# A change to a kernel

A Trainium2 kernel in raw Bass. Each change is traced through the code before it is run; then its result is given, and at the end why.

## The inputs

From the reference program:

~~~python
kernel_name = 'mk_cond_resid_d2_seqx_r2_b2dd2d'
~~~

The reference program's inputs, by name, type and shape:

~~~text
x: float32 [2, 2048, 512]
cond_1024: float32 [2, 512]
L0_cond_router_w: float32 [8, 512]
L0_cond_router_t_w: float32 [8, 512]
L0_cond_router_bias: float32 [8]
L0_cond_sw1: float32 [1024, 512]
L0_cond_sw3: float32 [1024, 512]
L0_cond_sw2: float32 [512, 1024]
L0_cond_rw1: float32 [8, 256, 512]
L0_cond_rw2: float32 [8, 512, 256]
L1_cond_W_z: float32 [512, 512]
L1_cond_U_z: float32 [512, 512]
L1_cond_C_z: float32 [512, 512]
L1_cond_b_z: float32 [512]
L1_cond_W_r: float32 [512, 512]
L1_cond_U_r: float32 [512, 512]
L1_cond_C_r: float32 [512, 512]
L1_cond_b_r: float32 [512]
L1_cond_W: float32 [512, 512]
L1_cond_U: float32 [512, 512]
L1_cond_C: float32 [512, 512]
L1_cond_b: float32 [512]
~~~

## The kernel

This version passes the check below. Parts that the changes do not touch are left out, as marked.

~~~python
from contextlib import ExitStack
import concourse.bass as bass
from concourse import mybir
ALU = mybir.AluOpType
ACT = mybir.ActivationFunctionType
AX = mybir.AxisListType
F32 = mybir.dt.float32
F32R = mybir.dt.float32r
F16 = mybir.dt.float16
BF16 = mybir.dt.bfloat16
I32 = mybir.dt.int32
P = 128
D = 512
KD = D // P
B = 2
T = 2048
TILE = 512
TILES = B * T // TILE
TT = TILE // P
BLOCKS = B * T // P
E = 8
HS = 1024
HR = 256
TOP_K = 2
EPS = 1e-9
SCALE = 1.0 / 3.0
PARTS = 3
NONE = -3.0e38
CH = 128
# ... lines 30 to 39 stand in the diff
    pass
def constants(nc, ctx, g):
    sb = lambda n, s, d: ctx.enter_context(nc.sbuf_tensor(n, s, d))
    g.ident = sb("ident", [P, P], F32)
    g.ident_b = sb("ident_b", [P, P], BF16)
    g.ones = sb("ones", [P, P], F32)
# ... lines 46 to 65 left out
def tokens(nc, g, x, cond, router_w, router_t_w, router_bias, ahead):
    with ExitStack() as ctx:
        sb = lambda n, s, d=F32: ctx.enter_context(nc.sbuf_tensor(n, s, d))
        ps = lambda n, s, d=F32: ctx.enter_context(nc.psum_tensor(n, s, d))
        sem = lambda n: ctx.enter_context(nc.semaphore(n))
# ... lines 71 to 77 left out
        score, chosen, replaced, mask, kept, gate, rest, top, find = [sb(n, [P, BLOCKS, E]) for n in (
            "score", "chosen", "replaced", "mask", "kept", "gate", "rest", "top", "find")]
# ... lines 80 to 92 left out
        gates_turned, gates_kept, step = sem("gates_turned"), sem("gates_kept"), sem("route_step")
        x_v = x.rearrange("b (i a p) d -> (b i) p a d", a=TT, p=P)
        half_tiles = TILES // 2
        scores_p = small_t[:, :, :, :].rearrange("p a b c -> p (a b c)")
        with nc.Block() as block:
# ... lines 98 to 117 left out
            def _(pe):
                pe.wait_ge(small_loaded, 64)
                for w, n in ((0, E), (1, E), (2, B)):
                    for k in range(KD):
                        last = nc.tensor.transpose(small_t[:, w, k, 0:n], small[0:n, w, k * P:(k + 1) * P],
# ... lines 123 to 125 left out
                for k in range(KD):
                    last = nc.tensor.matmul(logits_p[0][:, 0:B], router_t[:, k, 1, :], g.cond_t[:, k, :],
# ... lines 128 to 130 left out
                with pe.Fori(0, half_tiles) as pair:
                    for q in range(2):
                        tile = 2 * pair + q
                        pe.wait_ge(x_loaded[q], 16 * (pair + 1))
                        for a in range(TT):
# ... lines 136 to 139 left out
                            for k in range(KD):
                                last = nc.tensor.transpose(turned[a][:, k, :], x_rows[q][:, a, k * P:(k + 1) * P],
# ... lines 142 to 146 left out
                        for k in range(KD):
                            last = nc.tensor.matmul(logits_p[q][:], router_t[:, k, 0, :], x_cols[q][:, k, :],
# ... lines 149 to 151 left out
                for i in range(BLOCKS):
                    last = nc.tensor.transpose(turned[0][:, :, :].rearrange("p k q -> p (k q)")[:, i * E:(i + 1) * E],
# ... lines 154 to 156 left out
                for i in range(BLOCKS // 8):
                    if i >= 1:
                        pe.wait_ge(gates_kept, i)
                    for a in range(8):
                        last = nc.tensor.transpose(
# ... lines 162 to 180 left out
            def _(dve):
# ... lines 182 to 230 left out
                for q in range(PARTS):
                    last = nc.vector.tensor_copy(parts[:, :, q, :], left[q][:])
# ... lines 233 to 241 left out
RAW = 16
# ... lines 243 to 245 left out
def turned_weights(nc, g, raw, views, loaded, hi, lo, tag):
    with ExitStack() as ctx:
        sem = lambda n: ctx.enter_context(nc.semaphore(n + tag))
        banks = 8
        blocks = [ctx.enter_context(nc.psum_tensor(f"blocks{q}{tag}", [P, 4 * P], F32)) for q in range(banks)]
        turned, hi_done, lo_done = sem("raw_turned"), sem("hi_done"), sem("lo_done")
        units = range(len(views))
        with nc.Block() as block:
# ... lines 254 to 259 left out
            def _(pe):
                for u in units:
# ... lines 262 to 265 left out
                    for k in range(4):
                        last = nc.tensor.transpose(blocks[u % banks][:, k * P:(k + 1) * P], raw[:, u % RAW, k, :],
# ... lines 268 to 281 left out
def experts(nc, g, hi, lo, plain, blocks, gated, ahead, tag):
    with ExitStack() as ctx:
        sb = lambda n, s, d=F32: ctx.enter_context(nc.sbuf_tensor(n + tag, s, d))
        ps = lambda n, s, d=F32: ctx.enter_context(nc.psum_tensor(n + tag, s, d))
        sem = lambda n: ctx.enter_context(nc.semaphore(n + tag))
# ... lines 287 to 306 left out
        with nc.Block() as block:
# ... lines 308 to 322 left out
            def _(pe):
                pe.sem_inc(hid_used, 2)
                def product(to, slots, columns, first=True, last=True):
                    for k, (slot, col) in enumerate(slots):
# ... lines 327 to 330 left out
                        ins = nc.tensor.matmul(to, a_lo, b_hi, start=False, stop=last and k == len(slots) - 1)
                    return ins
                x_at = lambda k: (x_hi[:, k, :], x_lo[:, k, :])
                def down(i, j):
# ... lines 335 to 337 left out
                    for m in range(KD):
                        ins = product(out[m][:], [(down0 + j, m * P)],
# ... lines 340 to 343 left out
                with pe.Fori(0, TILES) as i:
                    pe.wait_ge(x_split, i + 1)
                    for j in range(blocks):
                        product(up[j % 2][:], [(j, k * P) for k in range(KD)], x_at).then_inc(up_done, 1)
                        if gated:
                            product(factor[j % 2][:], [(blocks + j, k * P) for k in range(KD)], x_at
# ... lines 350 to 359 left out
            def _(act):
                def split(i):
                    act.wait_ge(x_loaded, 16 * (i + 1))
                    for k in range(KD):
                        nc.scalar.activation(x_hi[:, k, :], x_cols[:, k, :], ACT.Copy).then_inc(x_hi_done, 1)
                nc.scalar.activation(table_in[:], g.ones[:, 0:1], ACT.Silu if gated else ACT.Gelu)
                split(0)
                with act.Fori(0, TILES) as i:
# ... lines 368 to 374 left out
            def _(dve):
                dve.sem_inc(out_kept, KD)
                def split(i):
                    for k in range(KD):
                        dve.wait_ge(x_hi_done, KD * i + k + 1)
                        ins = nc.vector.tensor_tensor(x_lo[:, k, :], x_cols[:, k, :], x_hi[:, k, :].bitcast(F32),
                                                      ALU.subtract)
                    ins.then_inc(x_split, 1)
                split(0)
                with dve.Fori(0, TILES) as i:
                    for j in range(blocks):
# ... lines 386 to 390 left out
                        nc.vector.tensor_tensor(hidden[j % 2], bent[j % 2], factor[j // per % 2][:], ALU.mult
# ... lines 392 to 399 left out
                    for m in range(KD):
# ... lines 401 to 404 left out
                        nc.vector.scalar_tensor_tensor(base[:, m, :], out[m][:], SCALE, base[:, m, :],
                                                       ALU.mult, ALU.add).then_inc(out_kept, 1)
def input_shares(nc, g, weights, steps, conds, biases):
    with ExitStack() as ctx:
        sem = lambda n: ctx.enter_context(nc.semaphore("in_" + n))
        sb = lambda n, s, d=F32: ctx.enter_context(nc.sbuf_tensor("in_" + n, s, d))
        ps = lambda n, s: ctx.enter_context(nc.psum_tensor("in_" + n, s, F32))
        w_raw = [sb(f"w{c}", [P, KD, D]) for c in range(3)]
        u_raw = w_raw
        bias, rows_sb = sb("bias", [1, 3, D]), sb("rows_sb", [B, 3, D])
        x1, table_in = sb("x1", [P, KD, TILE]), sb("table_in", [P, 1])
        x_hi, x_lo = [[sb(f"x_{n}{q}", [P, KD, TILE], F32R) for q in range(2)] for n in ("hi", "lo")]
# ... lines 417 to 423 stand in the diff
        w_loaded, u_loaded, c_loaded = sem("w_loaded"), sem("u_loaded"), sem("c_loaded")
        hi_done, rest_done = sem("hi_done"), sem("rest_done")
        rows_done, rows_kept = sem("rows_done"), sem("rows_kept")
        x1_loaded, x_hi_done, x_split = sem("x1_loaded"), sem("x_hi_done"), sem("x_split")
        sum_done = sem("sum_done")
# ... lines 429 to 431 left out
        cleared, gain_done = sem("cleared"), sem("gain_done")
# ... lines 433 to 436 left out
        with nc.Block() as block:
            @block.sync
            def _(sp):
# ... lines 440 to 450 left out
                with sp.Fori(0, TILES) as i:
                    sp.wait_ge(x_split, i + 1)
                    sp.dma_start(x1[:], g.x1_t[(i + 1) % TILES]).then_inc(x1_loaded, 16)
# ... lines 454 to 459 left out
                    sp.dma_start(g.guess[i].rearrange("q p a k t -> p q (a k t)"), guess[:].rearrange("p q a k t -> p q (a k t)")
                                 ).then_inc(guess_stored, 16)
                sp.wait_ge(stored, 3 * 16 * (TILES + 1))
                sp.wait_ge(guess_stored, 16 * (TILES + 1))
                sp.wait_ge(x1_loaded, 16 * (TILES + 1))
            @block.tensor
            def _(pe):
# ... lines 467 to 475 left out
                for c, m in blocks:
                    last = nc.tensor.transpose(cols[:, c, m, :], rows_sb[:, c, m * P:(m + 1) * P], g.ident[0:B, 0:B])
                last.then_inc(rows_done, 1)
                pe.wait_ge(rest_done, 3)
                with pe.Fori(0, TILES // 2) as pair:
                    for q in range(2):
                        i = 2 * pair + q
                        pe.wait_ge(x_split, i + 1)
                        for n, (c, m) in enumerate(blocks):
                            pe.wait_ge(kept_a if n % 2 == 0 else kept_v, each * i + n // 2 + 1)
                            to, cut = bank[n % banks][:], slice(m * P, (m + 1) * P)
                            for k in range(KD):
                                nc.tensor.matmul(to, g.w_hi[:, c, k, cut], x_hi[q][:, k, :], start=k == 0, stop=False)
                                nc.tensor.matmul(to, g.w_hi[:, c, k, cut], x_lo[q][:, k, :], start=False, stop=False)
                                last = nc.tensor.matmul(to, g.w_lo[:, c, k, cut], x_hi[q][:, k, :], start=False,
                                                        stop=k == KD - 1)
                            last.then_inc(sum_done, 1)
            @block.scalar
            def _(act):
                act.sem_inc(kept_a, 3)
                act.sem_inc(gates_done, 3)
                nc.scalar.activation(table_in[:], g.ones[:, 0:1], ACT.Sigmoid)
                act.wait_ge(w_loaded, 3 * 16)
                for c in range(3):
                    nc.scalar.activation(g.w_hi[:, c, :, :], w_raw[c][:], ACT.Copy).then_inc(hi_done, 1)
                def split(i, q):
                    act.wait_ge(x1_loaded, 16 * (i + 1))
                    nc.scalar.activation(x_hi[q][:], x1[:], ACT.Copy).then_inc(x_hi_done, 1)
                split(0, 0)
                act.wait_ge(rows_kept, 4)
                for b in range(B):
                    with act.Fori(b * TILES // 4, (b + 1) * TILES // 4) as pair:
                        for q in range(2):
                            i = 2 * pair + q
                            for n, (c, m) in enumerate(blocks):
# ... lines 511 to 516 left out
                                nc.scalar.activation(shares[:, :, c, m, :], bank[n % banks][:], ACT.Identity,
# ... lines 518 to 520 left out
                                if n == 2 * KD:
# ... lines 522 to 524 left out
                                    nc.scalar.activation(z0[:], shares[:, :, Z], ACT.Sigmoid).then_inc(gates_done, 1)
                                    nc.scalar.activation(guess[:, :, 0, :, 1:CH + 1], shares[:, :, Z], ACT.Sigmoid,
                                                         scale=-1.0).then_inc(gates_done, 1)
                            act.wait_ge(kept_a, each * i + 9)
                            act.wait_ge(kept_v, each * i + 9)
                            nc.scalar.activation(cand0[:], shares[:, :, C], ACT.Tanh).then_inc(gates_done, 1)
                    if b == 0:
                        act.wait_ge(u_loaded, 3 * 16)
                        for c in range(3):
                            nc.scalar.activation(g.u_hi[:, c, :, :], u_raw[c][:], ACT.Copy).then_inc(hi_done, 1)
                for c in range(3):
                    act.wait_ge(rest_done, c + 4)
                    nc.scalar.activation(g.u_lo[:, c, :, :], u_raw[c][:], ACT.Copy, scale=LOW)
# ... lines 538 to 544 stand in the diff
                                            ALU.subtract).then_inc(rest_done, 1)
                for c in range(3):
                    dve.wait_ge(rows_done, c + 1)
                    nc.vector.tensor_copy(rows_sb[:, c, :], rows[:]).then_inc(rows_kept, 1)
                def split(i, q):
                    dve.wait_ge(x_hi_done, i + 1)
# ... lines 551 to 556 left out
                for b in range(B):
                    with dve.Fori(b * TILES // 4, (b + 1) * TILES // 4) as pair:
                        for q in range(2):
                            i = 2 * pair + q
                            for n, (c, m) in enumerate(blocks):
# ... lines 562 to 567 left out
                                nc.vector.tensor_scalar(shares[:, :, c, m, :], bank[n % banks][:],
                                                        g.gate_bias[:, c, m, b:b + 1], None, ALU.add
# ... lines 570 to 573 left out
                            nc.vector.tensor_tensor(guess[:, :, 1, :, 1:CH + 1], z0[:], cand0[:], ALU.mult
                                                    ).then_inc(gain_done, 1)
                    if b == 0:
                        for c in range(3):
                            dve.wait_ge(hi_done, c + 4)
                            nc.vector.tensor_tensor(u_raw[c][:], u_raw[c][:], g.u_hi[:, c, :, :], ALU.subtract
                                                    ).then_inc(rest_done, 1)
def gru(nc, g, out):
    with ExitStack() as ctx:
# ... lines 583 to 594 stand in the diff
        y, y_rows = sb("y", flat), sb("y_rows", [P, D])
        bank = [[ctx.enter_context(nc.psum_tensor(f"gate{c}_b{b}", flat, F32)) for c in range(3)] for b in range(B)]
# ... lines 597 to 603 stand in the diff
        gain_done, h_done = sem("gain_done"), sem("h_done")
        rh_done, h_sent_done = sem("rh_done"), sem("h_sent_done")
        rh_sent_done = sem("rh_sent_done")
        h_fine_done, rh_fine_done = sem("h_fine_done"), sem("rh_fine_done")
        h_squared, rh_squared = sem("h_squared"), sem("rh_squared")
        change_done, change_squared = sem("change_done"), sem("change_squared")
        y_done, y_turn_done, y_kept = sem("y_done"), sem("y_turn_done"), sem("y_kept")
        y_stored = sem("y_stored")
        table_in = ctx.enter_context(nc.sbuf_tensor("table_warmed", [P, 1], F32))
        banks_taken, cleared = [ctx.enter_context(nc.semaphore(n)) for n in ("banks_taken", "cleared")]
        shares, guesses = [t.rearrange("i q p c k t -> (i q) p c k t") for t in (g.shares, g.guess)]
# ... lines 615 to 621 stand in the diff
                for k in range(1, TURNS):
                    turn(c, k, None)
                turn(c + 1, 0, c)
        with nc.Block() as block:
            @block.sync
            def _(sp):
                for b in streams:
                    sp.sem_inc(y_stored[b], 16)
                    sp.dma_start(share_in[b][:], shares[b * CHUNKS]).then_inc(share_loaded[b], 16)
                    sp.dma_start(guess[b][:], guesses[b * CHUNKS]).then_inc(guess_loaded[b], 16)
                with sp.Fori(0, CHUNKS // PER_TILE) as i, sp.Fori(0, PER_TILE) as q:
                    c = i * PER_TILE + q
                    after_c = (c + 1) % CHUNKS
# ... lines 635 to 641 stand in the diff
                                     [:, :, bass.ds(q * CH, CH)]).then_inc(x_add_loaded[b], 16)
                    for b in streams:
                        sp.wait_ge(y_kept[b], c + 2)
                        sp.dma_start(out[b, bass.ds(c * CH, CH), :], y_rows[b][:]).then_inc(y_stored[b], 16)
                for b in streams:
                    sp.wait_ge(y_stored[b], 16 * (CHUNKS + 1))
# ... lines 648 to 650 left out
            def _(pe):
                for b in streams:
                    pe.sem_inc(y_turn_done[b], 1)
                    for c in range(3):
                        for k in range(KD):
                            ins = nc.tensor.matmul(bank[b][c][:, k, :], g.ident[:], g.ones[:], start=k == 0,
                                                   stop=k == KD - 1, skip_group_check=True)
                ins.then_inc(banks_taken, 1)
                def add(to, weights, columns):
                    for m in range(KD):
                        for k in range(KD):
                            ins = nc.tensor.matmul(to[:, m, :], weights[:, k, m * P:(m + 1) * P], columns[:, k, :],
# ... lines 663 to 694 stand in the diff
                all_turns(pe, turn)
            @block.scalar
            def _(act):
                for b in streams:
                    act.sem_inc(h_squared[b], LATE)
                    act.sem_inc(rh_squared[b], LATE)
                    act.sem_inc(change_squared[b], 1)
                    act.sem_inc(y_kept[b], 1)
                nc.scalar.activation(table_in[:], g.ones[:, 0:1], ACT.Sigmoid)
                def seed(b, gate, c):
                    act.wait_ge(share_loaded[b], 16 * (c + 1))
                    nc.scalar.activation(bank[b][gate][:], share_in[b][:, gate], ACT.Copy).then_inc(seeded[b], 1)
# ... lines 707 to 770 stand in the diff
                    for b in streams:
                        seed(b, gate, 0)
                all_turns(act, turn)
            @block.gpsimd
            def _(pool):
# ... lines 776 to 782 stand in the diff
                            pool.wait_ge(h_step_done[b], n + 1)
                            if k == 1:
# ... lines 785 to 791 stand in the diff
                                pool.wait_ge(rh_step_done[b], n + 1)
                                if k > 1:
                                    pool.wait_ge(rh_sent_done[b], c * (TURNS - 2) + k - 1)
                                nc.gpsimd.tensor_tensor(rh_sent[b][:], (rh_head if k == 1 else rh_sent)[b][:],
                                                        rh_step[b][:], ALU.add).then_inc(rh_sent_done[b], 1)
                    if k == TURNS - 1:
                        for b in streams:
                            pool.wait_ge(h_done[b], n + 1)
                            pool.wait_ge(x_add_loaded[b], 16 * (c + 1))
                            pool.wait_ge(y_turn_done[b], c + 1)
                            nc.gpsimd.tensor_tensor(y[b][:], x_add[b][:], after(h[b]), ALU.add).then_inc(y_done[b], 1)
                            pool.wait_ge(h_sent_done[b], (TURNS - 1) * (c + 1))
                            pool.wait_ge(change_squared[b], c + 1)
                            nc.gpsimd.tensor_tensor(change[b][:], before(h[b]), h_sent[b][:], ALU.subtract
                                                    ).then_inc(change_done[b], 1)
                all_turns(pool, turn)
            @block.vector
# ... lines 809 to 852 stand in the diff
                            continue
                        if k > 0:
# ... lines 855 to 861 stand in the diff
                all_turns(dve, turn)
def all_settled(nc, g):
    with ExitStack() as ctx:
        below = ctx.enter_context(nc.sbuf_tensor("below", [P, CHECKS, B, CHUNKS], F32))
        count = ctx.enter_context(nc.sbuf_tensor("count", [P, 1], F32))
        number = ctx.enter_context(nc.psum_tensor("number", [1, 1], F32))
        compared, counted, summed = [ctx.enter_context(nc.semaphore(n)) for n in ("compared", "counted", "summed")]
        with nc.Block() as block:
            @block.vector
            def _(dve):
                for kind in range(CHECKS):
                    nc.vector.tensor_scalar(below[:, kind], g.left[:, kind], BOUNDS[kind], None, ALU.is_le
                                            ).then_inc(compared, 1)
                dve.wait_ge(compared, CHECKS)
                nc.vector.tensor_reduce(count[:], below[:].rearrange("p a b c -> p (a b c)"), AX.X, ALU.add
                                        ).then_inc(counted, 1)
                dve.wait_ge(summed, 1)
                nc.vector.tensor_scalar(g.settled[:], number[:], float(P * CHECKS * B * CHUNKS), None, ALU.is_equal)
# ... lines 880 to 883 left out
def step_by_step(nc, g, steps, out):
    with ExitStack() as ctx:
        sb = lambda n, s, d=F32: ctx.enter_context(nc.sbuf_tensor("st_" + n, s, d))
        ps = lambda n, s: ctx.enter_context(nc.psum_tensor("st_" + n, s, F32))
        sem = lambda n: ctx.enter_context(nc.semaphore("st_" + n))
        flat = [P, B, KD, CH]
        shares = g.shares.rearrange("i q p c k t -> (i q) p c k t")
        x_in = sb("x_in", flat)
        share = sb("share", [P, 3, B, KD, CH])
        states, y, y_rows = sb("states", flat), sb("y", flat), sb("y_rows", [P, B, D])
        u = [sb(f"u{c}", [P, KD, D]) for c in range(3)]
        h, rh, keep, cand = [sb(n, [P, B, KD]) for n in ("h", "rh", "keep", "cand")]
        sums, gates = sb("sums", [P, 3, B, KD]), sb("gates", [P, 2, B, KD])
        kept, gain = sb("kept", [P, B, KD]), sb("gain", [P, B, KD])
        of_h, of_rh, y_turned = ps("of_h", [P, 2, B, KD]), ps("of_rh", [P, B, KD]), ps("y_turned", [P, D])
        u_loaded, x_loaded, share_loaded = sem("u_loaded"), sem("x_loaded"), sem("share_loaded")
        h_done = sem("h_done")
        of_h_done, rz_sum, rz_done, keep_done, rh_done = [
            sem(n) for n in ("of_h_done", "rz_sum", "rz_done", "keep_done", "rh_done")]
        of_rh_done, c_sum, cand_done, parts_done = [sem(n) for n in ("of_rh_done", "c_sum", "cand_done", "parts_done")]
        state_kept, y_done, y_turn_done, y_kept, y_stored = [
            sem(n) for n in ("state_kept", "y_done", "y_turn_done", "y_kept", "y_stored")]
# ... lines 906 to 911 left out
        with nc.Block() as block:
            @block.sync
            def _(sp):
                def run():
                    sp.sem_inc(y_stored, 16 * B)
                    for c in range(3):
                        sp.dma_start(u[c][:], steps[c].rearrange("(k p) n -> p k n", p=P)).then_inc(u_loaded, 16)
                    with sp.Fori(0, CHUNKS // PER_TILE) as i, sp.Fori(0, PER_TILE) as q:
                        c = i * PER_TILE + q
                        for b in range(B):
                            sp.dma_start(share[:, :, b], shares[b * CHUNKS + c]).then_inc(share_loaded, 16)
                            sp.dma_start(x_in[:, b], g.x1_t[b * (TILES // B) + i]
                                         [:, :, bass.ds(q * CH, CH)]).then_inc(x_loaded, 16)
                        for b in range(B):
                            sp.wait_ge(y_kept, B * c + b + 1)
                            sp.dma_start(out[b, bass.ds(c * CH, CH), :], y_rows[:, b]).then_inc(y_stored, 16)
                    sp.wait_ge(y_stored, 16 * B * (CHUNKS + 1))
                where_unsettled(sp, run)
            @block.tensor
            def _(pe):
                def add(to, weights, columns):
                    for m in range(KD):
                        for k in range(KD):
                            ins = nc.tensor.matmul(to[:, :, m], weights[:, k, m * P:(m + 1) * P], columns[:, :, k],
                                                   start=k == 0, stop=k == KD - 1)
                    return ins
                def run():
                    pe.wait_ge(u_loaded, 3 * 16)
                    with pe.Fori(0, CHUNKS) as c:
                        with pe.Fori(0, CH) as t:
                            n = c * CH + t + 1
                            pe.wait_ge(h_done, n)
                            for gate in (R, Z):
                                ins = add(of_h[:, gate], u[gate], h)
                            ins.then_inc(of_h_done, 1)
                            pe.wait_ge(rh_done, n)
                            add(of_rh, u[C], rh).then_inc(of_rh_done, 1)
                        pe.wait_ge(y_done, c + 1)
                        for b in range(B):
                            if b == 1:
                                pe.wait_ge(y_kept, B * c + 1)
                            for k in range(KD):
                                ins = nc.tensor.transpose(y_turned[:, k * P:(k + 1) * P], y[:, b, k, :], g.ident[:])
                            ins.then_inc(y_turn_done, 1)
                where_unsettled(pe, run)
            @block.scalar
            def _(act):
                def run():
                    with act.Fori(0, CHUNKS) as c:
                        with act.Fori(0, CH) as t:
                            n = c * CH + t + 1
                            act.wait_ge(rz_sum, n)
                            nc.scalar.activation(gates[:], sums[:, 0:2], ACT.Sigmoid).then_inc(rz_done, 1)
                            nc.scalar.activation(keep[:], sums[:, Z], ACT.Sigmoid, scale=-1.0).then_inc(keep_done, 1)
                            act.wait_ge(c_sum, n)
                            nc.scalar.activation(cand[:], sums[:, C], ACT.Tanh).then_inc(cand_done, 1)
                        for b in range(B):
                            act.wait_ge(y_turn_done, B * c + b + 1)
                            act.wait_ge(y_stored, 16 * B * (c + 1))
                            nc.scalar.activation(y_rows[:, b], y_turned[:], ACT.Copy).then_inc(y_kept, 1)
# ... lines 972 to 976 left out
            def _(dve):
                def run():
                    nc.vector.memset(h[:], 0.0).then_inc(h_done, 1)
                    with dve.Fori(0, CHUNKS) as c:
                        with dve.Fori(0, CH) as t:
                            n = c * CH + t + 1
# ... lines 983 to 985 left out
                            for gate in (R, Z):
                                ins = nc.vector.tensor_tensor(sums[:, gate], of_h[:, gate],
                                                              share[:, gate, :, :, at].rearrange("p b k t -> p b (k t)"),
                                                              ALU.add)
                            ins.then_inc(rz_sum, 1)
                            dve.wait_ge(rz_done, n)
                            nc.vector.tensor_tensor(rh[:], gates[:, R], h[:], ALU.mult).then_inc(rh_done, 1)
                            dve.wait_ge(keep_done, n)
                            nc.vector.tensor_tensor(kept[:], keep[:], h[:], ALU.mult).then_inc(parts_done, 1)
                            dve.wait_ge(of_rh_done, n)
                            nc.vector.tensor_tensor(sums[:, C], of_rh[:],
                                                    share[:, C, :, :, at].rearrange("p b k t -> p b (k t)"), ALU.add
                                                    ).then_inc(c_sum, 1)
                            dve.wait_ge(cand_done, n)
                            nc.vector.tensor_tensor(gain[:], gates[:, Z], cand[:], ALU.mult).then_inc(parts_done, 1)
                            dve.wait_ge(parts_done, 2 * n)
                            nc.vector.tensor_tensor(h[:], kept[:], gain[:], ALU.add).then_inc(h_done, 1)
                            dve.wait_ge(h_done, n + 1)
                            nc.vector.tensor_copy(states[:, :, :, at].rearrange("p b k t -> p b (k t)"), h[:]
                                                  ).then_inc(state_kept, 1)
                        dve.wait_ge(state_kept, CH * (c + 1))
                        dve.wait_ge(x_loaded, 16 * B * (c + 1))
                        nc.vector.tensor_tensor(y[:], x_in[:], states[:], ALU.add).then_inc(y_done, 1)
                where_unsettled(dve, run)
def build(nc, x, cond, router_w, router_t_w, router_bias, sw1, sw3, sw2, rw1, rw2,
          w_z, u_z, c_z, b_z, w_r, u_r, c_r, b_r, w_c, u_c, c_c, b_c, out):
    g = Shared()
# ... lines 1013 to 1019 stand in the diff
    up = rw1.rearrange("e h d -> (e h) d")
    down = rw2.rearrange("e (k p) (j q) -> e j p k q", p=P, q=P)
    shared_units = ([rows4(sw1, j) for j in range(n_s)] + [rows4(sw3, j) for j in range(n_s)]
                    + [cols4(sw2, j) for j in range(n_s)])
    routed_units = [rows4(up, j) for j in range(n_r)] + [down[j // per, j % per] for j in range(n_r)]
    with ExitStack() as ctx:
        sb = lambda n, s, d, to=ctx: to.enter_context(nc.sbuf_tensor(n, s, d))
# ... lines 1027 to 1045 left out
        g.u_hi, g.u_lo = [sb(f"u_{s}", [P, 3, KD, D], F16) for s in ("hi", "lo")]
        g.left = sb("left", [P, CHECKS, B, CHUNKS], F32)
# ... lines 1048 to 1076 left out
~~~

## The check

Each version is built for the chip and then run in the instruction-level simulator with its race detector on. The run must end, and the outputs must be finite and agree with the reference within bounds. A version can fail by a data race, a semaphore race, a deadlock, NaN or inf, wrong values, a read of memory that it has not written, or a refusal by the build. The simulator fills memory that was never written with NaN and refuses most reads of bytes that still belong to an earlier tile. The race detector takes semaphore waits and drains, with what follows from them, as order. Queue order serves between TensorE's matmuls and transposes, except in the row-tile case below; on another engine it does not order a compute instruction's write after an earlier compute instruction's read, whatever the distance. It also counts as data races, when nothing orders them, two engines on one PSUM bank and 32-partition quadrant, reads included; two matmuls from different row tiles of one tiling mode into one bank and quadrant; and two Pool instructions in which different Q7 cores both read or both write the same 16 partitions, the cores being counted from each operand's start partition. A wait on an engine's compute instruction covers its earlier compute instructions. Most reads of SBUF or PSUM bytes last written under another tensor's name are refused, padding included.

## Change 1, to the kernel above

~~~diff
--- before.py
+++ after.py
@@ -30,10 +30,12 @@
 CHUNKS = T // CH
 PER_TILE = TILE // CH
 TURNS = 7
-FINE = 4
+COARSE = 3
+FINE = 3
 LATE = TURNS - 1 - FINE
 LOW = 2048.0
 R, Z, C = range(3)
+ROW = CH + 2
 CHECKS = 2 * LATE + 1
 BOUNDS = [KD * CH * x * x for x in [1e-3] * (2 * LATE) + [1e-6]]
 class Shared:
@@ -417,7 +419,7 @@
         shares = sb("shares", [P, PER_TILE, 3, KD, CH])
         c_raw = shares[:].rearrange("p q c k t -> p (q c k t)").rearrange("p (c k n) -> p c k n", c=3, k=KD)
         z0, cand0 = [sb(n, [P, PER_TILE, KD, CH], F16) for n in ("z0", "cand0")]
-        guess = sb("guess", [P, PER_TILE, 2, KD, CH + 1], F16)
+        guess = sb("guess", [P, PER_TILE, 2, KD, ROW], F16)
         banks = 6
         bank = [ps(f"bank{q}", [P, PER_TILE, CH]) for q in range(banks)]
         rows, cols = ps("rows", [B, D]), ps("cols", [P, 3, KD, B])
@@ -538,7 +540,8 @@
             @block.vector
             def _(dve):
                 dve.sem_inc(kept_v, 3)
-                nc.vector.memset(guess[:, :, :, :, 0:1], 0.0).then_inc(cleared, 1)
+                for column in (0, CH + 1):
+                    nc.vector.memset(guess[:, :, :, :, column:column + 1], 0.0).then_inc(cleared, 1)
                 for c in range(3):
                     dve.wait_ge(hi_done, c + 1)
                     nc.vector.tensor_tensor(g.w_lo[:, c, :, :], w_raw[c][:], g.w_hi[:, c, :, :].bitcast(F32),
@@ -583,12 +586,14 @@
         sb = lambda n, s, d=F32: [ctx.enter_context(nc.sbuf_tensor(f"{n}_b{b}", s, d)) for b in range(B)]
         sem = lambda n: [ctx.enter_context(nc.semaphore(f"{n}_b{b}")) for b in range(B)]
         flat = [P, KD, CH]
-        long = [P, KD, CH + 1]
-        share_in, guess, x_add = sb("share_in", [P, 3, KD, CH]), sb("guess_in", [P, 2, KD, CH + 1], F16), sb("x_add", flat)
-        h, keep, gain, h_guess = sb("h", long), sb("keep", long), sb("gain", long), sb("h_guess", long)
+        long = [P, KD, ROW]
+        share_in, guess, x_add = sb("share_in", [P, 3, KD, CH]), sb("guess_in", [P, 2, KD, ROW], F16), sb("x_add", flat)
+        h, keep, gain = sb("h", long), sb("keep", long), sb("gain", long)
         r, z, cand, rh = sb("r", flat), sb("z", flat), sb("cand", flat), sb("rh", flat)
         h_sent, rh_sent = sb("h_sent", flat), sb("rh_sent", flat)
-        h_head, rh_head = sb("h_head", flat, F16), sb("rh_head", flat, F16)
+        r16, z16, cand16, rh16 = [sb(n, flat, F16) for n in ("r16", "z16", "cand16", "rh16")]
+        h16, gain16 = sb("h16", long, F16), sb("gain16", long, F16)
+        h_head, rh_head = sb("h_head", long, F16), sb("rh_head", flat, F16)
         h_step, rh_step = sb("h_step", flat, F16), sb("rh_step", flat, F16)
         h_fine, rh_fine = sb("h_fine", flat, F16), sb("rh_fine", flat, F16)
         change, square = sb("change", flat), sb("square", [P, CHECKS, KD, CH])
@@ -597,7 +602,7 @@
         y_turned = [ctx.enter_context(nc.psum_tensor(f"y_turned_b{b}", [P, D], F32)) for b in range(B)]
         share_loaded, guess_loaded, x_add_loaded = sem("share_loaded"), sem("guess_loaded"), sem("x_add_loaded")
         seeded = sem("seeded")
-        start_done, h_guess_done = sem("start_done"), sem("h_guess_done")
+        start_done = sem("start_done")
         h_step_done, rh_step_done = sem("h_step_done"), sem("rh_step_done")
         r_sum, z_sum, c_sum = sem("r_sum"), sem("z_sum"), sem("c_sum")
         r_done, cand_done = sem("r_done"), sem("cand_done")
@@ -615,7 +620,6 @@
         streams = range(B)
         before = lambda t: t[:, :, 0:CH]
         after = lambda t: t[:, :, 1:CH + 1]
-        line = lambda t: t[:].rearrange("p k t -> p (k t)")
         def all_turns(eng, turn):
             turn(0, 0, None)
             with eng.Fori(0, CHUNKS) as c:
@@ -635,7 +639,7 @@
                     for b in streams:
                         sp.wait_ge(seeded[b], 3 * (c + 1))
                         sp.dma_start(share_in[b][:], shares[b * CHUNKS + after_c]).then_inc(share_loaded[b], 16)
-                        sp.wait_ge(h_guess_done[b], c + 1)
+                        sp.wait_ge(h_step_done[b], TURNS * c + 1)
                         sp.dma_start(guess[b][:], guesses[b * CHUNKS + after_c]).then_inc(guess_loaded[b], 16)
                         sp.wait_ge(y_done[b], c + 1)
                         sp.dma_start(x_add[b][:], g.x1_t[b * (TILES // B) + i]
@@ -663,32 +667,42 @@
                                                    start=False, stop=m == KD - 1 and k == KD - 1,
                                                    skip_group_check=True)
                     return ins
-                def turn(c, k, y_of):
+                def turn(c, k, before_c):
                     n = c * TURNS + k
                     def total(b, gate, done):
                         if k == 0:
                             pe.wait_ge(seeded[b], 3 * c + gate + 1)
                         if gate == C:
                             pe.wait_ge(rh_step_done[b], n + 1)
-                            step, fine, fine_done = rh_head[b] if k == 0 else rh_step[b], rh_fine[b], rh_fine_done[b]
+                            step = rh_head[b][:] if k == 0 else rh_step[b][:]
                         else:
                             pe.wait_ge(h_step_done[b], n + 1)
-                            step, fine, fine_done = h_head[b] if k == 0 else h_step[b], h_fine[b], h_fine_done[b]
-                        ins = add(bank[b][gate], g.u_hi[:, gate], step)
-                        if k == FINE:
-                            pe.wait_ge(fine_done, c + 1)
-                            ins = add(bank[b][gate], g.u_lo[:, gate], fine)
-                        ins.then_inc(done[b], 1)
+                            step = before(h_head[b]) if k == 0 else h_step[b][:]
+                        add(bank[b][gate], g.u_hi[:, gate], step).then_inc(done[b], 1)
+                    def low(b, gate):
+                        pe.wait_ge(cand_done[b], n + 1)
+                        if gate == C:
+                            pe.wait_ge(rh_fine_done[b], c + 1)
+                        else:
+                            pe.wait_ge(h_fine_done[b], c + 1)
+                        add(bank[b][gate], g.u_lo[:, gate], (rh_fine if gate == C else h_fine)[b][:])
                     total(0, R, r_sum)
                     total(0, Z, z_sum)
                     total(1, R, r_sum)
                     total(0, C, c_sum)
                     total(1, Z, z_sum)
                     total(1, C, c_sum)
-                    if y_of is not None:
+                    if k == FINE:
                         for b in streams:
-                            pe.wait_ge(y_done[b], y_of + 2)
-                            pe.wait_ge(y_kept[b], y_of + 1)
+                            low(b, Z)
+                            low(b, C)
+                    if k == FINE + 1:
+                        for b in streams:
+                            low(b, R)
+                    if before_c is not None:
+                        for b in streams:
+                            pe.wait_ge(y_done[b], before_c + 2)
+                            pe.wait_ge(y_kept[b], before_c + 1)
                             for k in range(KD):
                                 ins = nc.tensor.transpose(y_turned[b][:, k * P:(k + 1) * P], y[b][:, k, :], g.ident[:])
                             ins.then_inc(y_turn_done[b], 1)
@@ -707,64 +721,74 @@
                 def sum_squares(b, what, kind, c):
                     return nc.scalar.activation(square[b][:, kind], what, ACT.Square,
                                                 accum_out=g.left[:, kind, b, bass.ds(c, 1)])
-                def turn(c, k, y_of):
+                def turn(c, k, before_c):
                     n = c * TURNS + k
                     last, late = k == TURNS - 1, k - FINE - 1
+                    coarse = k < COARSE
                     def fine_h(b):
-                        if k == FINE:
-                            act.wait_ge(h_done[b], n)
-                            nc.scalar.activation(h_fine[b][:], before(h[b]), ACT.Copy, scale=1 / LOW
-                                                 ).then_inc(h_fine_done[b], 1)
+                        act.wait_ge(h_done[b], n)
+                        nc.scalar.activation(h_fine[b][:], before(h16[b]), ACT.Copy, scale=1 / LOW
+                                             ).then_inc(h_fine_done[b], 1)
                     def fine_rh(b):
-                        if k == FINE:
-                            act.wait_ge(rh_done[b], c * (TURNS - 1) + k)
-                            nc.scalar.activation(rh_fine[b][:], rh[b][:], ACT.Copy, scale=1 / LOW
-                                                 ).then_inc(rh_fine_done[b], 1)
+                        act.wait_ge(rh_done[b], c * (TURNS - 1) + k)
+                        nc.scalar.activation(rh_fine[b][:], rh[b][:], ACT.Copy, scale=1 / LOW
+                                             ).then_inc(rh_fine_done[b], 1)
                     def reset_gate(b):
                         act.wait_ge(r_sum[b], n + 1)
-                        nc.scalar.activation(r[b][:], bank[b][R][:], ACT.Sigmoid).then_inc(r_done[b], 1)
+                        nc.scalar.activation((r16 if coarse else r)[b][:], bank[b][R][:], ACT.Sigmoid
+                                             ).then_inc(r_done[b], 1)
                     def update_gate(b):
                         act.wait_ge(z_sum[b], n + 1)
-                        nc.scalar.activation(z[b][:], bank[b][Z][:], ACT.Sigmoid)
+                        nc.scalar.activation((z16 if coarse else z)[b][:], bank[b][Z][:], ACT.Sigmoid)
                         nc.scalar.activation(after(keep[b]), bank[b][Z][:], ACT.Sigmoid, scale=-1.0)
                     def candidate(b):
                         act.wait_ge(c_sum[b], n + 1)
-                        nc.scalar.activation(cand[b][:], bank[b][C][:], ACT.Tanh).then_inc(cand_done[b], 1)
+                        nc.scalar.activation((cand16 if coarse else cand)[b][:], bank[b][C][:], ACT.Tanh
+                                             ).then_inc(cand_done[b], 1)
                     def late_h(b):
-                        if late >= 0:
-                            act.wait_ge(h_step_done[b], n + 1)
-                            sum_squares(b, h_step[b][:], 2 * late, c).then_inc(h_squared[b], 1)
-                    def late_rh(b):
-                        if late >= 0:
-                            act.wait_ge(rh_step_done[b], n + 1)
-                            sum_squares(b, rh_step[b][:], 2 * late + 1, c).then_inc(rh_squared[b], 1)
-                    fine_h(0)
-                    late_h(0)
+                        act.wait_ge(h_step_done[b], n + 1)
+                        sum_squares(b, h_step[b][:], 2 * late, c).then_inc(h_squared[b], 1)
+                    def late_rh(b, late, chunk, n):
+                        act.wait_ge(rh_step_done[b], n + 1)
+                        sum_squares(b, rh_step[b][:], 2 * late + 1, chunk).then_inc(rh_squared[b], 1)
+                    if k == FINE:
+                        fine_h(0)
+                    if late >= 0:
+                        late_h(0)
                     reset_gate(0)
                     update_gate(0)
-                    fine_h(1)
                     reset_gate(1)
-                    fine_rh(0)
                     if last:
                         act.wait_ge(r_done[0], n + 1)
                         seed(0, R, c + 1)
+                    if k == FINE:
+                        fine_h(1)
+                    if late >= 0:
+                        late_h(1)
+                    if before_c is not None:
+                        late_rh(1, LATE - 1, before_c, n - 1)
                     candidate(0)
+                    if k == FINE:
+                        fine_rh(0)
                     update_gate(1)
-                    fine_rh(1)
                     candidate(1)
                     if last:
                         act.wait_ge(cand_done[1], n + 1)
                         for b, gate in ((0, Z), (1, R), (0, C), (1, Z), (1, C)):
                             seed(b, gate, c + 1)
-                    late_h(1)
-                    for b in streams:
-                        late_rh(b)
-                    if y_of is not None:
+                    if k == FINE:
+                        fine_rh(1)
+                    if late >= 0:
+                        late_rh(0, late, c, n)
+                        if not last:
+                            late_rh(1, late, c, n)
+                    if before_c is not None:
                         for b in streams:
-                            act.wait_ge(change_done[b], y_of + 2)
-                            sum_squares(b, change[b][:], CHECKS - 1, y_of).then_inc(change_squared[b], 1)
-                            act.wait_ge(y_turn_done[b], y_of + 2)
-                            act.wait_ge(y_stored[b], 16 * (y_of + 1))
+                            act.wait_ge(change_done[b], before_c + 2)
+                            sum_squares(b, change[b][:], CHECKS - 1, before_c).then_inc(change_squared[b], 1)
+                        for b in streams:
+                            act.wait_ge(y_turn_done[b], before_c + 2)
+                            act.wait_ge(y_stored[b], 16 * (before_c + 1))
                             nc.scalar.activation(y_rows[b][:], y_turned[b][:], ACT.Copy).then_inc(y_kept[b], 1)
                 act.wait_ge(banks_taken, 1)
                 for gate in range(3):
@@ -776,7 +800,7 @@
                 for b in streams:
                     pool.sem_inc(y_done[b], 1)
                     pool.sem_inc(change_done[b], 1)
-                def turn(c, k, y_of):
+                def turn(c, k, before_c):
                     n = c * TURNS + k
                     if k >= 1:
                         for b in streams:
@@ -785,7 +809,7 @@
                                 pool.wait_ge(change_done[b], c + 1)
                             else:
                                 pool.wait_ge(h_sent_done[b], c * (TURNS - 1) + k - 1)
-                            nc.gpsimd.tensor_tensor(h_sent[b][:], (h_head if k == 1 else h_sent)[b][:], h_step[b][:],
+                            nc.gpsimd.tensor_tensor(h_sent[b][:], before(h_head[b]) if k == 1 else h_sent[b][:], h_step[b][:],
                                                     ALU.add).then_inc(h_sent_done[b], 1)
                         if k < TURNS - 1:
                             for b in streams:
@@ -809,44 +833,49 @@
             def _(dve):
                 for b in streams:
                     nc.vector.memset(h[b][:], 0.0).then_inc(cleared, 1)
-                    nc.vector.memset(keep[b][:, :, 0:1], 0.0).then_inc(cleared, 1)
-                dve.wait_ge(cleared, 2 * B)
+                    for t in (keep, gain, gain16):
+                        nc.vector.memset(t[b][:], 0.0).then_inc(cleared, 1)
+                dve.wait_ge(cleared, 4 * B)
+                def scan(b, to, keep, gain):
+                    flat = lambda t: t.rearrange("p k t -> p (k t)")
+                    return nc.vector.tensor_tensor_scan(flat(to), flat(keep), flat(gain), 0.0, ALU.mult, ALU.add)
                 def begin(b, c):
-                    last = h[b][:, :, CH:CH + 1]
                     dve.wait_ge(guess_loaded[b], 16 * (c + 1))
-                    nc.vector.tensor_copy(guess[b][:, 1, :, 0:1], last).then_inc(start_done[b], 1)
-                    nc.vector.tensor_copy(gain[b][:, :, 0:1], last).then_inc(start_done[b], 1)
-                    dve.wait_ge(start_done[b], 2 * (c + 1))
-                    nc.vector.tensor_tensor_scan(line(h_guess[b]), guess[b][:, 0].rearrange("p k t -> p (k t)"),
-                                                 guess[b][:, 1].rearrange("p k t -> p (k t)"), 0.0,
-                                                 ALU.mult, ALU.add).then_inc(h_guess_done[b], 1)
-                    dve.wait_ge(h_guess_done[b], c + 1)
-                    nc.vector.tensor_copy(h_head[b][:], before(h_guess[b])).then_inc(h_step_done[b], 1)
-                def turn(c, k, y_of):
+                    for to in (guess[b][:, 1], gain16[b][:], gain[b][:]):
+                        nc.vector.tensor_copy(to[:, :, 0:1], h[b][:, :, CH:CH + 1]).then_inc(start_done[b], 1)
+                    dve.wait_ge(start_done[b], 3 * (c + 1))
+                    scan(b, h_head[b][:], guess[b][:, 0], guess[b][:, 1]).then_inc(h_step_done[b], 1)
+                def turn(c, k, before_c):
                     n = c * TURNS + k
+                    states = h_head if k == 0 else h16 if k <= COARSE else h
+                    if k < COARSE:
+                        reset, update, candidate, product, gained, new = r16, z16, cand16, rh16, gain16, h16
+                    else:
+                        reset, update, candidate, product, gained, new = r, z, cand, rh, gain, h
                     for b in streams:
                         dve.wait_ge(r_done[b], n + 1)
                         if k == 0:
-                            nc.vector.tensor_tensor(rh_head[b][:], r[b][:], before(h_guess[b]), ALU.mult
+                            dve.wait_ge(h_step_done[b], n + 1)
+                            nc.vector.tensor_tensor(rh_head[b][:], reset[b][:], before(states[b]), ALU.mult
                                                     ).then_inc(rh_step_done[b], 1)
                             continue
-                        nc.vector.tensor_tensor(rh[b][:], r[b][:], before(h[b]), ALU.mult).then_inc(rh_done[b], 1)
+                        nc.vector.tensor_tensor(product[b][:], reset[b][:], before(states[b]), ALU.mult
+                                                ).then_inc(rh_done[b], 1)
                         dve.wait_ge(rh_done[b], c * (TURNS - 1) + k)
                         if k > 1:
                             dve.wait_ge(rh_sent_done[b], c * (TURNS - 2) + k - 1)
                         if k == 1 or k > FINE + 1:
                             dve.wait_ge(rh_squared[b], LATE * (c + 1) + max(k - FINE - 1, 0))
-                        nc.vector.tensor_tensor(rh_step[b][:], rh[b][:], (rh_head if k == 1 else rh_sent)[b][:],
+                        nc.vector.tensor_tensor(rh_step[b][:], product[b][:], (rh_head if k == 1 else rh_sent)[b][:],
                                                 ALU.subtract).then_inc(rh_step_done[b], 1)
                     for b in streams:
                         dve.wait_ge(cand_done[b], n + 1)
-                        nc.vector.tensor_tensor(after(gain[b]), z[b][:], cand[b][:], ALU.mult
+                        nc.vector.tensor_tensor(after(gained[b]), update[b][:], candidate[b][:], ALU.mult
                                                 ).then_inc(gain_done[b], 1)
                         dve.wait_ge(gain_done[b], n + 1)
-                        if k == 0:
+                        if k == COARSE:
                             dve.wait_ge(change_done[b], c + 1)
-                        nc.vector.tensor_tensor_scan(line(h[b]), line(keep[b]), line(gain[b]), 0.0,
-                                                     ALU.mult, ALU.add).then_inc(h_done[b], 1)
+                        scan(b, new[b][:], keep[b][:], gained[b][:]).then_inc(h_done[b], 1)
                         dve.wait_ge(h_done[b], n + 1)
                         if k == TURNS - 1:
                             begin(b, c + 1)
@@ -855,7 +884,8 @@
                             dve.wait_ge(h_sent_done[b], c * (TURNS - 1) + k)
                         if k == 0 or k > FINE:
                             dve.wait_ge(h_squared[b], LATE * (c + 1) + max(k - FINE, 0))
-                        nc.vector.tensor_tensor(h_step[b][:], before(h[b]), (h_head if k == 0 else h_sent)[b][:],
+                        nc.vector.tensor_tensor(h_step[b][:], before(new[b]),
+                                                before(h_head[b]) if k == 0 else h_sent[b][:],
                                                 ALU.subtract).then_inc(h_step_done[b], 1)
                 for b in streams:
                     begin(b, 0)
@@ -1013,7 +1043,7 @@
     dram = lambda n, s, d=F32: nc.dram_tensor(n, s, d, kind="Internal").ap()
     g.x_t, g.shared, g.x1_t = [dram(n, [TILES, P, KD, TILE]) for n in ("x_t", "shared_t", "x1_t")]
     g.shares = dram("input_shares", [TILES, PER_TILE, P, 3, KD, CH])
-    g.guess = dram("first_guess", [TILES, PER_TILE, P, 2, KD, CH + 1], F16)
+    g.guess = dram("first_guess", [TILES, PER_TILE, P, 2, KD, ROW], F16)
     rows4 = lambda w, j: w[j * P:(j + 1) * P, :].rearrange("p (k q) -> p k q", q=P)
     cols4 = lambda w, j: w[:, j * P:(j + 1) * P].rearrange("(k p) q -> p k q", p=P)
     n_s, n_r, per = HS // P, E * HR // P, HR // P
~~~

### Trace

1. Hunks in order.
 - Constants: `COARSE = 3`, `FINE` 4 to 3, `ROW = CH + 2`. LATE becomes 3 and CHECKS 7.
 - `input_shares`: `guess` rows become 130 columns. The vector engine clears columns 0 and 129, with two increments of `cleared`.
 - `gru` buffers: `long` rows become ROW. `h_guess` goes; `r16, z16, cand16, rh16, h16, gain16` are new; `h_head` becomes a long F16 row.
 - Semaphores: `h_guess_done` goes. The sync queue waits on `h_step_done` before reloading `guess`.
 - PE: the u_lo products move to `low`, in turns FINE and FINE+1.
 - ACT: the low-precision gates choose new buffers, and the fine and late squares are reordered.
 - Pool: `before(h_head[b])` is read at k == 1.
 - DVE: new memsets, `scan`, a new `begin`, buffer choice by turn, and the wait on `change_done` moved from `k == 0` to `k == COARSE`.
 - DRAM `first_guess` gets ROW columns.

2. Shapes of the scan. A flattened row has 4 × 130 = 520 elements. In each k row, column 0 has keep 0 and gain equal to the starting state, columns 1 to 128 carry data, and column 129 has keep 0 and gain 0. The recurrence therefore restarts at every row. `guess` holds the same zeros from the two memsets in `input_shares`, stored by the DMA of whole rows. No printed line there waits on `cleared`, and some lines are left out of the text, so nothing is claimed about what orders the clears.

3. Who clears the new buffers in `gru`? Per stream there is one memset of h and three of `(keep, gain, gain16)`, so 4 × B = 8 increments against `dve.wait_ge(cleared, 4 * B)`. ACT's first write to `after(keep[b])` follows `z_sum`, whose matmuls follow `h_step_done`, which comes after that wait. `h16` is written by the k = 0 scan before any read: `states` is h16 only for k of 1 to 3. Columns 0 of `gain16` and `gain` are refreshed by `begin`, with `start_done` 3 × (c + 1).

4. Counts of `h_step_done`. `begin` gives one and turns 0 to 5 give six, so 7 per chunk. The scan of chunk c brings it to 7c + 1, and `sp.wait_ge(h_step_done[b], TURNS * c + 1)` releases the reload of `guess` exactly after its last reader. The count matches.

5. Does `low` write a PSUM bank that ACT is reading? At k = 3, `low(0, Z)` waits `cand_done[0] >= n + 1`. On ACT `update_gate(0)` comes before `candidate(0)`, and stream 1 has the same order, so Z and C have been read. At k = 4 `low(b, R)` has the same wait after `reset_gate(b)`. The next ACT reads need the next turn's `r_sum`, `z_sum` or `c_sum`, behind `low` in PE order. The banks are clean here.

6. Can `low` deadlock? `low(0, C)` needs `rh_fine_done[0]`, from `fine_rh(0)`, which needs `rh_done` at c·6 + 3, from DVE's turn 3. That product needs `r_done` only, supplied by matmuls issued before `low`. `candidate(1)` needs `total(1, C)`, also issued earlier. The chain ends.

7. Fine buffers. `fine_h` waits `h_done >= n`; at k = 3 that is the scan of turn 2, into h16, which is what it reads. `rh` is F32 at k = 3; DVE overwrites it at k = 4 after `r_done`, an ACT instruction behind `fine_rh`.

8. Squares. `h_squared` starts at 3; the k = 4 write needs 3(c + 1) + 1, met by `late_h` at k = 4. The last `late_rh(1, ...)` has moved to the next chunk's turn 0, and DVE at k = 1 waits `rh_squared >= 3(c + 1)`, which holds after it. Indices reach 2 × 2 + 1 = 5, and 6 is for `change`, within CHECKS = 7.

9. What did the moved `change_done` wait cover? Its obvious use is `h`: Pool reads `before(h[b])` for `change` and `after(h[b])` for y, both up to `change_done`. DVE now first overwrites `h` at k = 3, and the wait sits just before that scan. That use is preserved.

10. A second use: `h_step`. At k = 6 of chunk c, Pool runs `h_sent[b] = h_sent[b] + h_step[b]`, since its block is under `if k >= 1`. It starts on `h_step_done[b] >= n + 1` and ends on `h_sent_done` = 6(c + 1). DVE next writes `h_step[b]` at turn (c + 1, 0), because k = 6 takes `begin` and `continue`. That write's guards are `if k > 0: dve.wait_ge(h_sent_done...)`, which is skipped at k = 0, and `h_squared`, an ACT semaphore. Previously `change_done >= (c + 1) + 1 - 1 + 0`, as written in terms of the new chunk, stood in turn 0, and Pool issues `change` only after waiting `h_sent_done`.

11. The number in step 10 needs restating plainly. In turn 0 of chunk C the old wait was `change_done >= C + 1`; with the initial 1, that means Pool has finished `change` for chunks 0 to C − 1. For C = 1 it is 2, so the k = 6 addition of chunk 0 was complete. That wait is now at k = 3.

12. Does another path order Pool's k = 6 read before DVE's k = 0 write? Take C = 1.
 - DVE waits `r_done`, `h_step_done`, `rh`-free turn-0 work, `cand_done`, `gain_done`, `h_done`, `h_squared`.
 - ACT's turn (1, 0, 0) waits `change_done` only after `candidate(1)`, so `cand_done` does not inherit it. Seeds in turn 6 depend on `share_loaded`, released by `seeded`.
 - PE's turn (1, 0, 0) waits `y_done` only after all six totals.
 - The sync queue's `guess` reload for chunk 1 follows `h_step_done >= 1`; its `y_done` wait in trip 0 is met by the initial increment, and `y_kept >= 2` comes after those loads.
 - DVE's last waits on Pool are `h_sent_done >= 5` at k = 5 and `rh_sent_done >= 5` at k = 6, both for Pool's turn 5 work.

 No path includes the k = 6 addition. The Pool read of `h_step` and the DVE write of it are unordered, at chunk 1 and every later chunk, for both streams. The engines are independent and synchronise only through semaphores, as the Trainium skill's big-picture page states.

13. Remaining places. `h_sent` itself is guarded on Pool by `change_done` at k = 1. `h_head` is rewritten by `begin` after k = 1's Pool reader, covered by `h_sent_done` waits at k ≥ 1. `r16`, `z16`, `cand16` are rewritten only after sums that follow `h_step_done`. These hold.

14. Weighing. Shapes, counts, banks and progress come out right. The missing order on `h_step[b]` between Pool's turn 6 addition and DVE's turn 0 subtraction exists on every schedule, as no semaphore connects them, and a detector working from waits should report it on reaching chunk 1. The forecast is a data race.

Verdict before the run: it fails with a data race (chance of passing: 8 in 100).

### Result

The version failed with a data race.

~~~text
RaceCondition: Single-core race (core 0)
WRITE(h_step_b0) without proper synchronization with prior op READ(h_step_b0) which is Pool instruction #36, but this WRITE is only synchronized with Pool instructions through #35.
Prior Instruction I-5284 :  PL TensorTensor wait:S[h_sent_done_b0]>=R[Pool_tmp_5281] out=[dt.float32@h_sent_b0_set:[[512, 128], [1, 512]]] in=[dt.float32@h_sent_b0_set:[[512, 128], [1, 512]], dt.float16@h_step_b0_set:[[512, 128], [1, 512]]] op=AluOpType.add  update:S[h_sent_done_b0]++1
Current Instruction I-5588 : DVE TensorTensor wait:S[h_squared_b0]>=R[DVE_tmp_5557] out=[dt.float16@h_step_b0_set:[[512, 128], [1, 512]]] in=[dt.float16@h16_b0_set:[[520, 128], [130, 4], [1, 128]], dt.float16@h_head_b0_set:[[520, 128], [130, 4], [1, 128]]] op=AluOpType.subtract  update:S[h_step_done_b0]++1
~~~

## Trying a fix

Steps 10 to 12 found this fault. The READ is I-5284, Pool's `h_sent[b] + h_step[b]` at k = 6; the WRITE is I-5588, DVE's k = 0 subtraction, synchronized with Pool only through #35 instead of #36. It needs `h_sent_done` at 6 per finished chunk.

~~~diff
--- before.py
+++ after.py
@@ -881,5 +881,5 @@
                             begin(b, c + 1)
                             continue
-                        if k > 0:
+                        if k > 0 or before_c is not None:
                             dve.wait_ge(h_sent_done[b], c * (TURNS - 1) + k)
                         if k == 0 or k > FINE:
~~~

In turn 0 of chunk C the new wait asks for 6C, exactly the count after Pool's last addition for that stream, so the read precedes the write. That addition needs `h_step_done` 7C, already given by `begin`, so no cycle arises; later increments follow the wait. `change_done` stays at k == COARSE. The other reused buffers appear ordered. What remains is a fault past chunk 1 that this one hid, or F16 rounding outside the bounds. Chance of passing: 83 in 100.

The patched version passed the check.

The run confirms that waiting for Pool's addition clears the check; the patched version was not run on a chip. The patch cures the fault and gives up only the overlap of that addition with the DVE's turn 0 subtraction and with what the DVE has queued behind it. Restoring the `change_done` wait at `k == 0` would also serve, but takes back the move. In the forecast, "already given by `begin`" is false: `h_step_done` reaches 7C by turn 5's subtraction, and `begin` then makes it 7C + 1.

## Why change 1 failed

Before the change, the DVE's turn 0 waited for `change_done[b]`. Pool issues `change` only after waiting for `h_sent_done >= (TURNS - 1) * (c + 1)`, so that wait also covered the turn 6 addition. The Trainium skill's big-picture page settles the rule: engines are ordered only by semaphores. A chip is exposed too: a late Pool read would corrupt `h_sent`, and with it `change` and the settled test. That was not run.

The trace in hindsight. The forecast was right. Step 12 decided it, by exhausting the paths from Pool's turn 6 addition to the DVE's turn 0 write.

In step 10, "`change_done >= (c + 1) + 1 - 1 + 0`" is right only if c is the new chunk. With c the old chunk, as in the rest of that step, the removed wait was for c + 2. Step 11 gives the plain form, `C + 1`, which is 2 for chunk 1. The 8 clears, 7 `h_step_done` increments per chunk, LATE of 3 and the waits of 5 recount correctly.

Step 2 left the order of the clears in `input_shares` open, since lines there are left out; the pass of the patched version settles that for the check.

To carry over. When a wait is moved to a later turn because one buffer is now overwritten later, list every buffer whose reads or writes that wait also covered, and check the next access that conflicts with each, above all in the loop's first turn where the ordinary wait is skipped.
